# A change to a kernel

A Trainium2 kernel in raw Bass. Each change is traced through the code before it is run; then its result is given, and at the end why.

## The inputs

The reference program's inputs, by name, type and shape:

~~~text
x: float32 [6250, 128]
src: int32 [106250]
dst: int32 [106250]
edge_attr_16: float32 [106250, 16]
L0_gnn_W_self: float32 [128, 128]
L0_gnn_b_self: float32 [128]
L0_gnn_W_s2d: float32 [128, 128]
L0_gnn_b_s2d: float32 [128]
L0_gnn_W_d2s: float32 [128, 128]
L0_gnn_b_d2s: float32 [128]
L1_gnn_W1: float32 [128, 128]
L1_gnn_b1: float32 [128]
L1_gnn_W2: float32 [128, 128]
L1_gnn_b2: float32 [128]
L3_gnn_W0: float32 [144, 128]
L3_gnn_b0: float32 [128]
L3_gnn_W1: float32 [144, 128]
L3_gnn_b1: float32 [128]
L3_gnn_W2: float32 [272, 128]
L3_gnn_b2: float32 [128]
L3_gnn_W3: float32 [400, 128]
L3_gnn_b3: float32 [128]
~~~

## The kernel

This version passes the check below. Parts that the changes do not touch are left out, as marked.

~~~python
from contextlib import ExitStack
import numpy as np
import concourse.bass as bass
from concourse import mybir
N = 6250
E = 106250
D = 128
EDGE_DIM = 16
EC = EDGE_DIM + 1
EPS = 1e-5
P = 128
B = -(-N // P)
NP = B * P
LAST = N - (B - 1) * P
T = 832
FULL = E // T
REST = E - FULL * T
U = 4
G = T // U
ROW = P + 2
K = 7
RING = 4
PAD = NP
ROWS = (B + 1) * P * B
SPARE = (NP + 1) * B + 1
EXACT = 256
# ... lines 27 to 31 left out
ALU = mybir.AluOpType
ACT = mybir.ActivationFunctionType
AX = mybir.AxisListType.X
STEPS = [
# ... lines 36 to 47 left out
NORM_LINKS = 5
POST_LINKS = dict(add_scaled=1, layer0_end=2 + NORM_LINKS, gcn_hidden=2, layer1_end=3 + NORM_LINKS, hop=1,
                  layer2_end=2 + NORM_LINKS, edge0=1, edge1=3, edge2=3, edge3=1)
NORMED_BEFORE = {"layer0_end": B, "layer1_end": 2 * B, "layer2_end": 3 * B}
def post_links(step):
    return POST_LINKS[step["post"]] + (1 if step["xout"] is not None else 0)
def back(j):
    return min(d for d in range(1, K + 1) if (j - d) % K % RING == j % RING)
def plan(wide):
    widths = [1] * K if wide else [2, 2, 2, 1]
    passes, posts, done, generation, used = [], 0, None, 0, 0
    for step in STEPS:
        b0 = 0
        for q, n in enumerate(widths):
            passes.append(dict(step=step, q=q, b0=b0, n=n, done=done, generation=generation, used=used))
            used += B
            if done is not None:
                posts += K * done[2]
            done = (step, b0, n, posts)
            b0 += K * n
        if step["xout"] is not None:
            generation += 1
    return passes, done
def rows_count(g, i, j):
    of = sum(1 for other in range(K) if other % RING == j % RING)
    return i * (16 * of) + 16 * (of * K * g + j // RING + 1)
def split(width):
    return 512 * round(width * 0.55 / 512)
def cuts(width):
    return [(c, min(512, width - c)) for c in range(0, width, 512)]
class Names:
    pass
def build_gnn(nc, a):
    ctx = ExitStack()
    with ctx:
        def sb(name, shape, dt=F32):
            return ctx.enter_context(nc.sbuf_tensor(name, shape, dt))
        def sem(name):
            return ctx.enter_context(nc.semaphore(name))
        m = Names()
        m.wide_of, m.narrow_of = {}, {}
        for into in ("dst", "src"):
            w = nc.dram_tensor(f"counts_into_{into}", (ROWS, P), F32, kind="Internal").ap()
            m.wide_of[into] = w
            m.narrow_of[into] = w.bitcast(BF16).rearrange("r (h c) -> (r h) c", h=2)[0:ROWS, :]
        m.edge_sums_dram = nc.dram_tensor("edge_sums_t", (EC, NP), F32, kind="Internal").ap()
# ... lines 94 to 97 left out
        def part(n):
            cut[0] += n
            assert cut[0] <= arena.shape[1]
            return arena[:, cut[0] - n:cut[0]]
# ... lines 102 to 110 left out
        cut[0] = 0
        m.attr = part(T * EDGE_DIM).rearrange("p (t c) -> p t c", c=EDGE_DIM)
        m.key = part(2 * T).rearrange("p (t w) -> p t w", w=2)
        m.lo = part(T).bitcast(BF16).rearrange("p (t w) -> p t w", w=2)
        m.hi = part(T).bitcast(BF16).rearrange("p (t w) -> p t w", w=2)
        m.zeros = part(NP // 4)
        raw = part(2 * T)
        m.raw = raw.bitcast(I32).rearrange("p (w t) -> p w t", w=2)
        cut[0] -= 2 * T
        m.key_cols = part(2 * U).rearrange("p (j w) -> p j w", w=2)
        m.lo_cols = part(2 * U).rearrange("p (j w) -> p j w", w=2)
        m.hi_cols = part(2 * U).rearrange("p (j w) -> p j w", w=2)
        m.attr_cols = part(U * EDGE_DIM).rearrange("p (j c) -> p j c", c=EDGE_DIM)
        values = part(2 * U * ROW)
        m.values_wide = values.rearrange("p (j w c) -> p j w c", j=U, w=2)
        m.values = values[:, 0:U * ROW].bitcast(BF16).rearrange("p (j w c) -> p j w c", j=U, w=2)
        m.rows_r = sb("rows_r", [P, RING, 2 * K * P], F32R)
        m.staged_r = sb("staged_r", [P, RING, 2, D], F32R)
        m.ident_r = sb("ident_r", [P, P], F32R)
        m.index = sb("index", [P, 2 * U], U32)
        m.diag = sb("diag", [P, 2, 2, P])
        m.same = sb("same", [P, 2, 2, 2, 2 * P], BF16)
        m.cell = sb("cell", [P, 2, 2, 2, ROW], BF16)
        m.mark = sb("mark", [P, 2], I32)
        m.limit = sb("limit", [P, 2, 2, 2])
        m.late = sb("late", [P, 2, 2, 2])
        m.spare_late = sb("spare_late", [P, 2, 2, 2])
        m.late_row = sb("late_row", [P, 2, 2])
        m.node_lo = sb("node_lo", [P, 2, 2, P])
        m.node_hi = sb("node_hi", [P, 2, 2, 2, B], BF16)
        m.weighted = sb("weighted", [P, 2, 2, B, EDGE_DIM])
        m.ident = sb("ident", [P, P])
        m.ones = sb("ones", [P, P])
        m.iota = sb("iota", [P, P])
        m.iota_i = sb("iota_i", [P, P], I32)
        m.spare_i = sb("spare_i", [P, 2], I32)
        m.spare = sb("spare", [P, 2, 4])
# ... lines 148 to 158 left out
        m.scale = {k: sb(k, [P, B]) for k in ("inv_dst", "inv_src", "half_inv_dst", "half_inv_src",
                                              "dis_dst", "dis_src", "dis2_src")}
# ... lines 161 to 176 left out
        psum = ctx.enter_context(nc.psum_tensor("psum", [P, 8, 512], F32))
        m.acc = psum[:, 0:4, :].rearrange("p b n -> p (b n)")
        m.product = psum[:, 4, :]
        m.hist_dst = [psum[:, 0, 0:(B - B // 2) * EDGE_DIM], psum[:, 1, 0:(B // 2) * EDGE_DIM]]
        m.hist_banks = [psum[:, 0, :], psum[:, 1, :]]
        m.edges_of = [psum[:, 1, 512 - 2 * B:512 - B], psum[:, 1, 512 - B:512]]
        m.joined = [psum[:, 2 + j, 0:2 * ROW].rearrange("p (w c) -> p w c", w=2) for j in range(2)]
        m.key_row = [psum[:, 4 + q, :].rearrange("p (w c) -> p w c", w=2) for q in range(2)]
        m.edge_row = psum[:, 6, :]
        s = Names()
        s.edges_in = sem("edges_in")
        s.cols_own = sem("cols_own")
        s.blocks = sem("blocks")
        s.lo = sem("lo")
        s.cell = sem("cell")
        s.most = sem("most")
        s.most_row = sem("most_row")
        s.zeroed = sem("zeroed")
        s.landed = sem("landed")
        s.var = sem("var")
        s.std = sem("std")
        s.degree = sem("degree")
        s.root = sem("root")
        s.attr_in = sem("attr_in")
        s.x_in = sem("x_in")
        s.weights_in = sem("weights_in")
        s.consts = sem("consts")
        s.pads = sem("pads")
        s.zeros_set = sem("zeros_set")
        s.cols = sem("cols")
        s.diag = sem("diag")
        s.key_row = sem("key_row")
        s.same = sem("same")
        s.indexed = sem("indexed")
        s.joined = sem("joined")
        s.valued = sem("valued")
        s.hist_in = sem("hist_in")
        s.hist = sem("hist")
        s.flag_ready = sem("flag_ready")
        s.chain = sem("chain")
        s.pre_v = sem("pre_v")
        s.pre_t = sem("pre_t")
        s.pre_vt = sem("pre_vt")
        s.pre_done = sem("pre_done")
        s.edge_blk = sem("edge_blk")
        s.edge_t = sem("edge_t")
        s.edge_out = sem("edge_out")
        s.edge_stored = sem("edge_stored")
        s.into_dst = sem("into_dst")
        s.into_src = sem("into_src")
        s.wide_dst = sem("wide_dst")
        s.wide_src = sem("wide_src")
        s.used = sem("used")
        s.cast_act = sem("cast_act")
# ... lines 231 to 241 left out
        s.out_stored = sem("out_stored")
        s.ticks_pe = sem("ticks_pe")
        s.ticks_act = sem("ticks_act")
        s.ticks_dve = sem("ticks_dve")
# ... lines 246 to 254 left out
def hold(eng, sem, value, ticks):
    eng.wait_ge(sem, value)
    eng.sem_inc(ticks, 1)
def rows_of(m, into, wide):
    flat = (m.wide_of if wide else m.narrow_of)[into]
    return flat.rearrange("(n b) c -> n (b c)", b=B)
def sync_program(nc, block, a, m, s):
    @block.sync
    def _(sp):
# ... lines 264 to 276 left out
        for n in range(4):
            sp.dma_start(m.w_edge[0:EDGE_DIM, n, :], a.w_edge[n]).then_inc(s.weights_in, 16)
            sp.dma_start(m.w_edge[EDGE_DIM:EC, n, :], a.b_edge[n].rearrange("(o d) -> o d", o=1)).then_inc(
                s.weights_in, 16)
        for n in range(3):
            sp.dma_start(m.bias0[0:1, n, :], a.bias0[n].rearrange("(o d) -> o d", o=1)).then_inc(s.weights_in, 16)
        for n in range(2):
            sp.dma_start(m.bias1[:, n, :], a.bias1[n].rearrange("(o d) -> o d", o=1).broadcast_to([P, D])).then_inc(
                s.weights_in, 16)
        sp.wait_ge(s.pads, 3)
        whole = T * EDGE_DIM
        attr = m.attr.rearrange("p t c -> p (t c)")
        source = a.edge_attr.rearrange("e c -> (e c)")
        for p0, p1 in ((0, 112), (112, FULL)):
            sp.dma_start(attr[p0:p1, :], source[p0 * whole:p1 * whole].rearrange("(p t) -> p t", t=whole)).then_inc(
                s.attr_in, 16)
        sp.dma_start(attr[FULL:FULL + 1, 0:REST * EDGE_DIM],
# ... lines 294 to 299 left out
        wide = sp.value_load(m.flag[0:1, 0:1])
# ... lines 301 to 309 left out
def fill_zeros(sp, m, s, wide):
    zeros = m.zeros if wide else m.zeros.bitcast(BF16)
    n = zeros.shape[1]
    for into in ("dst", "src"):
        rows = rows_of(m, into, wide)
        with sp.Fori(0, B) as b:
            for c in range(0, NP, n):
                sp.dma_start(rows[bass.ds(b * P, P), c:c + n], zeros).then_inc(s.zeroed, 16)
def stream_rows(sp, a, m, s, wide):
    passes, _ = plan(wide)
# ... lines 320 to 324 left out
    for g, ps in enumerate(passes):
        rows = rows_of(m, ps["step"]["into"], wide)
        width = ps["n"] * K * P
        with sp.Fori(0, K) as i:
            for j in range(K):
# ... lines 330 to 335 left out
                sp.dma_start(ring[:, j % RING, 0:width],
                             rows[bass.ds(i * (K * P) + j * P, P), ps["b0"] * P:ps["b0"] * P + width]).then_inc(
                                 s.rows_in[j % RING], 16)
    sp.wait_ge(s.final, B)
# ... lines 340 to 342 left out
def pool_program(nc, block, a, m, s):
    @block.gpsimd
    def _(pool):
        pool.memset(m.raw, PAD).then_inc(s.pads, 1)
        pool.memset(m.x[:, B - 1, :], 0.0).then_inc(s.pads, 1)
        pool.memset(m.attr[:, REST:T, :], 0.0).then_inc(s.pads, 1)
        pool.iota(m.iota_i[:, :], pattern=[[1, P]], base=0, channel_multiplier=0).then_inc(s.consts, 1)
        pool.iota(m.spare_i[:, :], pattern=[[P, 2]], base=SPARE, channel_multiplier=1).then_inc(s.consts, 1)
        pool.iota(m.mark[:, 0:1], pattern=[[0, 1]], base=190 << 23, channel_multiplier=-(1 << 23)).then_inc(
            s.consts, 1)
        pool.iota(m.mark[:, 1:2], pattern=[[0, 1]], base=191 << 23, channel_multiplier=-(1 << 23)).then_inc(
            s.consts, 1)
        pool.memset(m.cell[:, :, :, :, P:ROW], 0.0).then_inc(s.consts, 1)
        pool.memset(m.limit[:, :, :, :], 0.0).then_inc(s.consts, 1)
        pool.memset(m.ones[:, :], 1.0).then_inc(s.consts, 1)
        pool.memset(m.nought[:, :], 0.0).then_inc(s.consts, 1)
        pool.memset(m.eps[:, :], EPS).then_inc(s.consts, 1)
# ... lines 360 to 363 left out
        pool.wait_ge(s.consts, 11)
        pool.tensor_copy(m.ident_r[:, :], m.ident[:, :]).then_inc(s.consts, 1)
        pool.sem_inc(s.landed, 2)
        add_edges(pool, m, s, False)
        pool.wait_ge(s.flag_ready, 1)
        wide = pool.value_load(m.flag[0:1, 0:1])
# ... lines 370 to 374 left out
def add_edges(pool, m, s, wide):
    values = m.values_wide if wide else m.values
    done = (s.wide_dst, s.wide_src) if wide else (s.into_dst, s.into_src)
    flat = m.wide_of if wide else m.narrow_of
    before = T if wide else 0
    zeros = m.zeros if wide else m.zeros.bitcast(BF16)
    n = zeros.shape[1]
    spare = 16 * (NP // n)
# ... lines 383 to 390 left out
    with pool.Fori(0, G) as g:
        for q in range(2):
            hold(pool, s.valued, g * U + (before + 2 * q + 4), s.ticks_pool)
            hold(pool, s.indexed, g * 2 + (before // 2 + q + 1), s.ticks_pool)
            for w, into in enumerate(("dst", "src")):
# ... lines 396 to 398 left out
                for j in (2 * q, 2 * q + 1):
                    pool.indirect_dma_start(
                        out=flat[into], out_offset=bass.IndirectOffsetOnAxis(ap=m.index[:, 2 * j + w:2 * j + w + 1], axis=0),
                        in_=values[:, j, w, 0:P], in_offset=None, compute_op=ALU.add).then_inc(done[w], 16)
def feed_blocks(pool, m, s, wide):
    passes, last = plan(wide)
    def feed(done, i, p):
        _, b0, n, posts = done
        hold(pool, s.product_ready, i * n + (posts + p + 1), s.ticks_pool)
        pool.dma_start(m.edge_slot[:, :], m.edge_sums_dram[:, bass.ds(i * (n * P) + (b0 + p) * P, P)]).then_inc(
            s.edge_ready, 16)
    def stage(ps, i, j):
        slot, used = j % RING, ps["used"]
        hold(pool, s.table_ready, i * K + (ps["generation"] * B + j + 1), s.ticks_pool)
        hold(pool, s.used, i * K + (used + K - back(j) + j + 1), s.ticks_pool)
        block = one(m.table[ps["step"]["xin"]], i * K + j)
        if wide:
            pool.tensor_copy(m.staged_wide[:, slot, :], block).then_inc(s.staged, 1)
        else:
            pool.tensor_copy(m.staged_r[:, slot, 0, :], block).then_inc(s.halved, 1)
            hold(pool, s.halved, i * K + (used + j + 1), s.ticks_pool)
            pool.tensor_tensor(m.staged_r[:, slot, 1, :], block, m.staged_r[:, slot, 0, :].bitcast(F32),
                               op=ALU.subtract).then_inc(s.staged, 1)
# ... lines 422 to 433 left out
def product_at(n):
    return [0, 3][0:n]
def finish_at(n):
    return [3, 6][0:n]
def scalar_program(nc, block, a, m, s):
    @block.scalar
    def _(act):
        act.wait_ge(s.consts, 12)
        act.sem_inc(s.valued, 2)
        with act.Fori(0, B) as b:
            deviation(nc, act, m, s, b)
            hold(act, s.pre_t, b + 1, s.ticks_act)
            nc.scalar.copy(m.vt[:, :], m.product[:, 0:P]).then_inc(s.pre_vt, 1)
        spread_keys(nc, act, m, s, False)
        act.wait_ge(s.degree, 2)
        for end in ("dst", "src"):
            nc.scalar.activation(m.root[end][:, :], m.scale[f"dis_{end}"][:, :], ACT.Sqrt, bias=m.nil[:, :]).then_inc(
                s.root, 1)
        with act.Fori(0, B) as b:
            hold(act, s.edge_t, b + 1, s.ticks_act)
            nc.scalar.copy(m.edge_sums_t[:, bass.ds(b * P, P)], m.edge_row[0:EC, 0:P]).then_inc(s.edge_out, 1)
        act.wait_ge(s.flag_ready, 1)
        wide = act.value_load(m.flag[0:1, 0:1])
# ... lines 457 to 460 left out
            hand_over_sums(nc, act, m, s, True)
        with act.Else():
            hand_over_sums(nc, act, m, s, False)
def deviation(nc, act, m, s, index):
    hold(act, s.var, index + 1, s.ticks_act)
    nc.scalar.activation(m.std[:, :], m.meanvar[:, 1:2], ACT.Sqrt, bias=m.eps[:, :]).then_inc(s.std, 1)
def spread_keys(nc, act, m, s, wide):
    values = m.values_wide if wide else m.values
    t0 = T if wide else 0
    with act.Fori(0, T // U) as g:
        hold(act, s.cols, g + (t0 // U + 1), s.ticks_act)
        for j in range(U):
            if j >= 2:
                hold(act, s.key_row, g * U + (t0 + j - 1), s.ticks_act)
            for w in range(2):
                last = nc.scalar.activation(m.diag[:, j % 2, w, :], m.ident[:, :], ACT.Copy,
                                            scale=m.key_cols[:, j, w:w + 1])
            last.then_inc(s.diag, 1)
        for q in range(2):
            if not wide:
                hold(act, s.cell, g * 2 + (t0 // 2 + q + 1), s.ticks_act)
                nc.scalar.copy(m.node_lo[:, q, :, :], m.cell[:, q, :, 0, 0:P]).then_inc(s.lo, 1)
            hold(act, s.landed, g * 2 + (t0 // 2 + q + 2), s.ticks_act)
            for tile in range(2):
                j = 2 * q + tile
                hold(act, s.joined, g * U + (t0 + j + 5), s.ticks_act)
                nc.scalar.copy(values[:, j, :, :], m.joined[tile]).then_inc(s.valued, 1)
def hand_over_sums(nc, act, m, s, wide):
    passes, last = plan(wide)
    evacuated = [0, 0]
    def slot(done, i, p):
        _, b0, n, posts = done
        hold(act, s.product_ready, i * n + (posts + p + 1), s.ticks_act)
        nc.scalar.copy(m.sums_slot[:, :], m.sums_t[:, bass.ds(i * (n * P) + p * P, P)]).then_inc(s.slot_ready, 1)
    def root(done, i, p):
        step, b0, n, _ = done
        if step["post"] in NORMED_BEFORE:
            deviation(nc, act, m, s, i * n + (b0 + p + NORMED_BEFORE[step["post"]]))
    for g, ps in enumerate(passes):
        done, width = ps["done"], ps["n"] * K * P
        n = done[2] if done else 0
        act.wait_ge(s.evac_act, evacuated[0]) if g else None
        act.wait_ge(s.evac_dve, evacuated[1]) if g else None
        if not (wide and done is None):
            with act.Fori(0, K) as i:
                for j in range(K):
                    if not wide:
                        cast(act, m, s, ps, g, i, j, width, False, s.ticks_act)
                    if done and j in finish_at(n):
                        root(done, i, finish_at(n).index(j))
                    if done and j in product_at(n):
                        slot(done, i, product_at(n).index(j))
        act.wait_ge(s.used, K + ps["used"] + B)
        for c, (at, size) in enumerate(cuts(width)):
            if c % 2 == 0:
                nc.scalar.copy(m.sums_t[:, at:at + size], m.acc[:, at:at + size]).then_inc(s.evac_act, 1)
            evacuated[c % 2] += 1
    act.wait_ge(s.evac_act, evacuated[0])
    act.wait_ge(s.evac_dve, evacuated[1])
    with act.Fori(0, K) as i:
        for p in range(last[2]):
            slot(last, i, p)
            root(last, i, p)
def cast(eng, m, s, ps, g, i, j, width, by_vector, ticks):
    slot = j % RING
    hold(eng, s.rows_in[slot], rows_count(g, i, j), ticks)
    hold(eng, s.used, i * K + (ps["used"] + K - back(j) + j + 1), ticks)
    at = split(width)
    if by_vector:
        eng.tensor_copy(m.rows_r[:, slot, at:width], m.ring_narrow[:, slot, at:width]).then_inc(s.cast_dve, 1)
    else:
        eng.copy(m.rows_r[:, slot, 0:at], m.ring_narrow[:, slot, 0:at]).then_inc(s.cast_act, 1)
class Chain:
    def __init__(self, dve, sem):
        self.dve, self.sem, self.base, self.at, self.turn, self.each = dve, sem, 0, 0, None, 0
    def enter(self, turn, each):
        self.turn, self.each, self.at = turn, each, 0
    def leave(self, rounds):
        assert self.at == self.each, (self.at, self.each)
        self.base += rounds * self.each
        self.turn = None
    def link(self, instruction):
        instruction.then_inc(self.sem, 1)
        if self.turn is None:
            self.base += 1
            self.dve.wait_ge(self.sem, self.base)
        else:
            self.at += 1
            self.dve.wait_ge(self.sem, self.turn * self.each + (self.base + self.at))
def one(tensor, b):
    return tensor[:, bass.ds(b, 1), :].rearrange("p o d -> p (o d)")
def normalize(nc, dve, chain, m, s, index, scale=None):
    v = nc.vector
    chain.link(v.bn_stats(m.stats[:, :], m.xn[:, :]))
# ... lines 555 to 565 left out
def write_table(nc, dve, chain, m, s, table, b):
    chain.link(nc.vector.tensor_scalar(one(m.table[table], b), m.v[:, :], 1.0, None, op0=ALU.mult))
    dve.sem_inc(s.table_ready, 1)
def vector_program(nc, block, a, m, s):
    @block.vector
    def _(dve):
        v = nc.vector
        chain = Chain(dve, s.chain)
# ... lines 574 to 586 left out
        chain.link(v.tensor_single_scalar(whole, m.raw, P - 1, op=ALU.bitwise_and))
        chain.link(v.tensor_copy(m.lo.rearrange("p t w -> p w t"), whole))
        chain.link(v.tensor_single_scalar(whole, m.raw, 7, op=ALU.logical_shift_right))
        chain.link(v.tensor_copy(m.hi.rearrange("p t w -> p w t"), whole))
        for w in range(2):
            chain.link(v.scalar_tensor_tensor(m.key[:, :, w], m.hi[:, :, 1 - w], float(P), m.lo[:, :, 1 - w],
                                              op0=ALU.mult, op1=ALU.add))
            chain.link(v.scalar_tensor_tensor(m.key[:, :, w], m.key[:, :, w], float(B), m.hi[:, :, w],
                                              op0=ALU.mult, op1=ALU.add))
        dve.wait_ge(s.x_in, 4 * 16)
        dve.wait_ge(s.weights_in, 25 * 16)
        chain.link(v.tensor_tensor(m.bias0_sum[:, :], m.bias0[:, 1, :], m.bias0[:, 2, :], op=ALU.add))
        chain.link(v.scalar_tensor_tensor(m.bias0_sum[:, :], m.bias0_sum[:, :], 0.5, m.bias0[:, 0, :],
                                          op0=ALU.mult, op1=ALU.add))
        with dve.Fori(0, B) as b:
            chain.enter(b, 1 + NORM_LINKS + 1 + 1)
            chain.link(v.tensor_scalar(m.xn[:, :], one(m.x, b), 1.0, None, op0=ALU.mult))
            normalize(nc, dve, chain, m, s, b)
            dve.sem_inc(s.pre_v, 1)
            write_table(nc, dve, chain, m, s, 0, b)
            hold(dve, s.pre_done, b + 1, s.ticks_dve)
            chain.link(v.tensor_tensor(one(m.x, b), m.product[:, 0:D], one(m.x, b), op=ALU.add))
        chain.leave(B)
        dve.wait_ge(s.attr_in, 3 * 16)
        index_edges(nc, dve, chain, m, s, False)
        dve.wait_ge(s.hist, T // 2 + 2)
        half = B - B // 2
        for (b0, b1), sums in zip(((0, half), (half, B)), m.hist_dst):
            chain.link(v.tensor_copy(m.edge_sums[:, b0:b1, 0:EDGE_DIM], sums.rearrange("p (b c) -> p b c", c=EDGE_DIM)))
        chain.link(v.tensor_copy(m.edge_sums[:, :, EDGE_DIM], m.edges_of[0]))
        chain.link(v.tensor_copy(m.n_src[:, :], m.edges_of[1]))
        n_dst = m.edge_sums[:, :, EDGE_DIM]
        for end, n in (("dst", n_dst), ("src", m.n_src[:, :])):
            inv, half_inv = m.scale[f"inv_{end}"][:, :], m.scale[f"half_inv_{end}"][:, :]
            chain.link(v.tensor_scalar(inv, n, 1.0, None, op0=ALU.max))
            chain.link(v.reciprocal(inv, inv))
            chain.link(v.tensor_scalar(half_inv, inv, 0.5, None, op0=ALU.mult))
            chain.link(v.tensor_scalar(m.scale[f"dis_{end}"][:, :], n, 1.0, None, op0=ALU.add))
            dve.sem_inc(s.degree, 1)
        dve.wait_ge(s.root, 2)
        for end in ("dst", "src"):
            chain.link(v.reciprocal(m.scale[f"dis_{end}"][:, :], m.root[end][:, :]))
        chain.link(v.tensor_tensor(m.scale["dis2_src"][:, :], m.scale["dis_src"][:, :], m.scale["dis_src"][:, :],
                                   op=ALU.mult))
        chain.link(v.tensor_reduce(out=m.most[:, 0:1], in_=n_dst, axis=AX, op=ALU.max))
        chain.link(v.tensor_reduce(out=m.most[:, 1:2], in_=m.n_src[:, :], axis=AX, op=ALU.max))
        v.tensor_tensor(m.most[:, 2:3], m.most[:, 0:1], m.most[:, 1:2], op=ALU.max).then_inc(s.most, 1)
        dve.wait_ge(s.most_row, 1)
        chain.link(v.tensor_reduce(out=m.rstd[0:1, 0:1], in_=m.product[0:1, 0:P], axis=AX, op=ALU.max))
        v.tensor_scalar(m.flag[0:1, 0:1], m.rstd[0:1, 0:1], float(EXACT), None, op0=ALU.is_gt).then_inc(
            s.flag_ready, 1)
        with dve.Fori(0, B) as b:
            v.tensor_scalar(m.edge_block[:, :], one(m.edge_sums, b), 1.0, None, op0=ALU.mult).then_inc(s.edge_blk, 1)
            hold(dve, s.edge_out, b + 1, s.ticks_dve)
        dve.wait_ge(s.flag_ready, 1)
        wide = dve.value_load(m.flag[0:1, 0:1])
        before = chain.base
# ... lines 644 to 648 left out
            index_edges(nc, dve, chain, m, s, True)
            finish_blocks(nc, dve, chain, m, s, True)
        with dve.Else():
            chain.base = before
            finish_blocks(nc, dve, chain, m, s, False)
def index_edges(nc, dve, chain, m, s, wide):
    v = nc.vector
    t0 = T if wide else 0
    values = m.values_wide if wide else m.values
    with dve.Fori(0, G) as g:
        chain.enter(g, 8)
        v.tensor_scalar(m.hi_cols, m.hi[:, bass.ds(g * U, U), :], 1.0, None, op0=ALU.mult).then_inc(s.cols_own, 1)
        v.tensor_scalar(m.lo_cols, m.lo[:, bass.ds(g * U, U), :], 1.0, None, op0=ALU.mult).then_inc(s.cols_own, 1)
        v.tensor_scalar(m.attr_cols, m.attr[:, bass.ds(g * U, U), :], 1.0, None, op0=ALU.mult).then_inc(s.cols_own, 1)
        v.tensor_scalar(m.key_cols, m.key[:, bass.ds(g * U, U), :], 1.0, None, op0=ALU.mult).then_inc(s.cols, 1)
        hold(dve, s.cols, g + (t0 // U + 1), s.ticks_dve)
        hold(dve, s.cols_own, g * 3 + (3 * t0 // U + 3), s.ticks_dve)
        def cells(q):
            hold(dve, s.joined, g * U + (t0 + 2 * q + 2), s.ticks_dve)
            if not wide:
                hold(dve, s.hist, g * 2 + (q + 1), s.ticks_dve)
            v.tensor_tensor(m.cell[:, q, :, :, 0:P],
                            m.iota[:, :].unsqueeze(1).unsqueeze(1).broadcast_to([P, 2, 2, P]),
                            m.lo_cols[:, 2 * q:2 * q + 2, :].unsqueeze(3).broadcast_to([P, 2, 2, P]),
                            op=ALU.is_equal).then_inc(s.cell, 1)
            if not wide:
                v.tensor_tensor(m.node_hi[:, q, :, :, :],
                                m.iota[:, 0:B].unsqueeze(1).unsqueeze(1).broadcast_to([P, 2, 2, B]),
                                m.hi_cols[:, 2 * q:2 * q + 2, :].unsqueeze(3).broadcast_to([P, 2, 2, B]),
                                op=ALU.is_equal).then_inc(s.blocks, 1)
        def weigh(q):
            hold(dve, s.blocks, g * 2 + (q + 1), s.ticks_dve)
            v.tensor_tensor(m.weighted[:, q, :, :, :],
                            m.attr_cols[:, 2 * q:2 * q + 2, :].unsqueeze(2).broadcast_to([P, 2, B, EDGE_DIM]),
                            m.node_hi[:, q, :, 0, :].unsqueeze(3).broadcast_to([P, 2, B, EDGE_DIM]),
                            op=ALU.mult).then_inc(s.hist_in, 1)
        def compare(q):
            hold(dve, s.key_row, g * U + (t0 + 2 * q + 2), s.ticks_dve)
            for tile in range(2):
                v.tensor_tensor(m.same[:, q, tile, :, :], m.key_row[q],
                                m.key_cols[:, 2 * q + tile, :].unsqueeze(2).broadcast_to([P, 2, 2 * P]),
                                op=ALU.is_equal).then_inc(s.same, 1)
        def index(q):
            pair = slice(2 * q, 2 * q + 2)
            hold(dve, s.valued, g * U + (t0 + 2 * q + 4), s.ticks_dve)
            chain.link(v.tensor_tensor(m.late[:, :, :, :], values[:, pair, :, P:ROW], m.limit[:, :, :, :],
                                       op=ALU.is_gt))
            chain.link(v.tensor_tensor(m.spare_late[:, :, :, :], m.late[:, :, :, :],
                                       m.spare[:, :, :].rearrange("p t (w c) -> p t w c", w=2), op=ALU.mult))
            chain.link(v.tensor_tensor(m.late_row[:, :, :], m.spare_late[:, :, :, 0], m.spare_late[:, :, :, 1],
                                       op=ALU.max))
            chain.link(v.tensor_tensor(m.index[:, 4 * q:4 * q + 4].rearrange("p (j w) -> p j w", w=2),
                                       m.late_row[:, :, :], m.key_cols[:, pair, :], op=ALU.max))
            dve.sem_inc(s.indexed, 1)
        cells(0)
        if not wide:
            weigh(0)
        compare(0)
        cells(1)
        compare(1)
        index(0)
        if not wide:
            weigh(1)
        index(1)
    chain.leave(G)
def finish_blocks(nc, dve, chain, m, s, wide):
    passes, last = plan(wide)
    def finish(done, i, p):
        step, b0, n, posts = done
        normed = NORMED_BEFORE.get(step["post"], 0)
        hold(dve, s.product_ready, i * n + (posts + p + 2), s.ticks_dve)
        finish_block(nc, dve, chain, m, s, step, i * n + (b0 + p), i * n + (b0 + p + normed))
    for g, ps in enumerate(passes):
        done, width = ps["done"], ps["n"] * K * P
        n = done[2] if done else 0
        if not (wide and done is None):
            with dve.Fori(0, K) as i:
                chain.enter(i, post_links(done[0]) * n if done else 0)
                for j in range(K):
                    if not wide:
                        cast(dve, m, s, ps, g, i, j, width, True, s.ticks_dve)
                    if done and j in finish_at(n):
                        finish(done, i, finish_at(n).index(j))
            chain.leave(K)
        dve.wait_ge(s.used, K + ps["used"] + B)
        for c, (at, size) in enumerate(cuts(width)):
            if c % 2:
                nc.vector.tensor_copy(m.sums_t[:, at:at + size], m.acc[:, at:at + size]).then_inc(s.evac_dve, 1)
    with dve.Fori(0, K) as i:
        chain.enter(i, post_links(last[0]) * last[2])
        for p in range(last[2]):
            finish(last, i, p)
    chain.leave(K)
def finish_block(nc, dve, chain, m, s, step, b, normed):
# ... lines 743 to 745 left out
    part = [m.product[:, D * n:D * (n + 1)] for n in range(3)]
    def by(name):
        return m.scale[name][:, bass.ds(b, 1)]
    def read():
        dve.sem_inc(s.product_read, 1)
# ... lines 751 to 775 left out
        chain.link(v.tensor_scalar(one(m.carry, b), part[1], 1.0, None, op0=ALU.mult))
# ... lines 777 to 783 left out
    elif post == "edge3":
        chain.link(v.scalar_tensor_tensor(x, part[0], by("inv_dst"), x, op0=ALU.mult, op1=ALU.add))
        read()
        dve.sem_inc(s.final, 1)
    if step["xout"] is not None:
        write_table(nc, dve, chain, m, s, step["xout"], b)
def tensor_program(nc, block, a, m, s):
    @block.tensor
    def _(pe):
        mm = nc.tensor.matmul
        pe.wait_ge(s.consts, 12)
        pe.wait_ge(s.weights_in, 25 * 16)
        with pe.Fori(0, B) as b:
            hold(pe, s.pre_v, b + 1, s.ticks_pe)
            mm(m.product[:, 0:P], m.v[:, :], m.ident[:, :], start=True, stop=True).then_inc(s.pre_t, 1)
            hold(pe, s.pre_vt, b + 1, s.ticks_pe)
            mm(m.product[:, 0:D], m.vt[:, :], m.w_self[:, :], start=True, stop=False)
            mm(m.product[:, 0:D], m.ones[0:1, :], m.bias0_sum[:, :], start=False, stop=True).then_inc(s.pre_done, 1)
        for bank in m.hist_banks:
            empty(mm, m, bank)
        pe.sem_inc(s.joined, 4)
        pe.sem_inc(s.hist, 2)
        join_edges(nc, pe, m, s, False)
        pe.wait_ge(s.most, 1)
        mm(m.product[0:1, 0:P], m.most[:, 2:3], m.ident[:, :], start=True, stop=True).then_inc(s.most_row, 1)
        with pe.Fori(0, B) as b:
            hold(pe, s.edge_blk, b + 1, s.ticks_pe)
            mm(m.edge_row[0:EC, 0:P], m.edge_block[:, :], m.ident[:, :], start=True, stop=True).then_inc(s.edge_t, 1)
        pe.sem_inc(s.used, K)
        pe.sem_inc(s.cast_act, K)
        pe.sem_inc(s.cast_dve, K)
        pe.sem_inc(s.product_ready, 1)
        pe.sem_inc(s.product_read, 1)
        pe.wait_ge(s.flag_ready, 1)
        wide = pe.value_load(m.flag[0:1, 0:1])
        with pe.If(wide == 1):
            join_edges(nc, pe, m, s, True)
            multiply(nc, pe, m, s, True)
        with pe.Else():
            multiply(nc, pe, m, s, False)
def empty(mm, m, bank):
    mm(bank[:, 0:2], m.nought[:, :], m.nought[:, 0:2], start=True, stop=True, skip_group_check=True)
def join_edges(nc, pe, m, s, wide):
    mm = nc.tensor.matmul
    t0 = T if wide else 0
    with pe.Fori(0, T // U) as g:
        for j in range(U):
            hold(pe, s.diag, g * U + (t0 + j + 1), s.ticks_pe)
            mm(m.key_row[j // 2][:, :, (j % 2) * P:(j % 2 + 1) * P], m.ones[:, :], m.diag[:, j % 2, :, :],
               start=True, stop=True).then_inc(s.key_row, 1)
        for q in range(2):
            hold(pe, s.cell, g * 2 + (t0 // 2 + q + 1), s.ticks_pe)
            hold(pe, s.same, g * U + (t0 + 2 * q + 2), s.ticks_pe)
            for tile in range(2):
                hold(pe, s.valued, g * U + (t0 + 2 * q + tile + 1), s.ticks_pe)
                for w in range(2):
                    for of in range(2):
                        last = mm(m.joined[tile][:, w, :], m.same[:, q, of, w, tile * P:(tile + 1) * P],
                                  m.cell[:, q, of, w, :], start=(of == 0), stop=(of == 1))
                last.then_inc(s.joined, 1)
            if not wide:
                hold(pe, s.lo, g * 2 + (q + 1), s.ticks_pe)
                hold(pe, s.hist_in, g * 2 + (q + 1), s.ticks_pe)
                half = (B - B // 2) * EDGE_DIM
                for tile in range(2):
                    for w in range(2):
                        mm(m.edges_of[w], m.cell[:, q, tile, w, 0:P], m.node_hi[:, q, tile, w, :], start=False,
                           stop=True, skip_group_check=True)
                    flat = m.weighted[:, q, tile, :, :].rearrange("p b c -> p (b c)")
                    mm(m.hist_dst[0], m.node_lo[:, q, tile, :], flat[:, 0:half], start=False, stop=True,
                       skip_group_check=True)
                    last = mm(m.hist_dst[1], m.node_lo[:, q, tile, :], flat[:, half:B * EDGE_DIM], start=False,
                              stop=True, skip_group_check=True)
                last.then_inc(s.hist, 1)
def multiply(nc, pe, m, s, wide):
    mm = nc.tensor.matmul
    passes, last = plan(wide)
    evacuated = [0, 0]
    def product(done, i, p):
        step, _, n, posts = done
        index = i * n + (posts + p)
        wide_w = len(step["w"]) * D
        if step["w"] == ("ident",):
            w = m.ident[:, :]
        else:
            first = m.w_at[step["w"][0]]
            w = m.w[:, first:first + len(step["w"]), :].rearrange("p n d -> p (n d)")
        hold(pe, s.slot_ready, index + 1, s.ticks_pe)
        hold(pe, s.product_read, index + 1, s.ticks_pe)
        edge = step.get("edge")
        done_ = mm(m.product[:, 0:wide_w], m.sums_slot[:, :], w, start=True, stop=edge is None)
        if edge:
            fed = posts - EDGE_POSTS_BEFORE
            hold(pe, s.edge_ready, i * (16 * n) + 16 * (fed + p + 1), s.ticks_pe)
            done_ = mm(m.product[:, 0:D], m.edge_slot[:, :], m.w_edge[:, int(edge[1]), :], start=False, stop=True)
        done_.then_inc(s.product_ready, 1)
    for g, ps in enumerate(passes):
# ... lines 881 to 923 left out
EDGE_POSTS_BEFORE = B * next(n for n, step in enumerate(STEPS) if "edge" in step)
_INS = ["x", "src", "dst", "edge_attr_16", "L0_gnn_W_self", "L0_gnn_b_self", "L0_gnn_W_s2d", "L0_gnn_b_s2d",
# ... lines 926 to 941 left out
def kernel(**inputs):
# ... lines 943 to 946 left out
    for name in _INS:
        array = np.ascontiguousarray(inputs[name])
        arrays[f"in_{name}_dram"] = array
        t[name] = nc.dram_tensor(f"in_{name}_dram", array.shape, mybir.dt.from_np(array.dtype),
                                 kind="ExternalInput").ap()
    t["out"] = nc.dram_tensor("out_0_dram", (N, D), F32, kind="ExternalOutput").ap()
# ... lines 953 to 956 left out
~~~

## The check

Each version is built for the chip and then run in the instruction-level simulator with its race detector on. The run must end, and the outputs must be finite and agree with the reference within bounds. A version can fail by a data race, a semaphore race, a deadlock, NaN or inf, wrong values, a read of memory that it has not written, or a refusal by the build. The simulator fills memory that was never written with NaN and refuses most reads of bytes that still belong to an earlier tile. The race detector takes semaphore waits and drains, with what follows from them, as order. Queue order serves between TensorE's matmuls and transposes, except in the row-tile case below; on another engine it does not order a compute instruction's write after an earlier compute instruction's read, whatever the distance. It also counts as data races, when nothing orders them, two engines on one PSUM bank and 32-partition quadrant, reads included; two matmuls from different row tiles of one tiling mode into one bank and quadrant; and two Pool instructions in which different Q7 cores both read or both write the same 16 partitions, the cores being counted from each operand's start partition. A wait on an engine's compute instruction covers its earlier compute instructions. Most reads of SBUF or PSUM bytes last written under another tensor's name are refused, padding included.

## Change 1, to the kernel above

~~~diff
--- before.py
+++ after.py
@@ -117,10 +117,6 @@
         raw = part(2 * T)
         m.raw = raw.bitcast(I32).rearrange("p (w t) -> p w t", w=2)
         cut[0] -= 2 * T
-        m.key_cols = part(2 * U).rearrange("p (j w) -> p j w", w=2)
-        m.lo_cols = part(2 * U).rearrange("p (j w) -> p j w", w=2)
-        m.hi_cols = part(2 * U).rearrange("p (j w) -> p j w", w=2)
-        m.attr_cols = part(U * EDGE_DIM).rearrange("p (j c) -> p j c", c=EDGE_DIM)
         values = part(2 * U * ROW)
         m.values_wide = values.rearrange("p (j w c) -> p j w c", j=U, w=2)
         m.values = values[:, 0:U * ROW].bitcast(BF16).rearrange("p (j w c) -> p j w c", j=U, w=2)
@@ -185,7 +181,6 @@
         m.edge_row = psum[:, 6, :]
         s = Names()
         s.edges_in = sem("edges_in")
-        s.cols_own = sem("cols_own")
         s.blocks = sem("blocks")
         s.lo = sem("lo")
         s.cell = sem("cell")
@@ -203,7 +198,6 @@
         s.consts = sem("consts")
         s.pads = sem("pads")
         s.zeros_set = sem("zeros_set")
-        s.cols = sem("cols")
         s.diag = sem("diag")
         s.key_row = sem("key_row")
         s.same = sem("same")
@@ -467,24 +461,30 @@
 def spread_keys(nc, act, m, s, wide):
     values = m.values_wide if wide else m.values
     t0 = T if wide else 0
-    with act.Fori(0, T // U) as g:
-        hold(act, s.cols, g + (t0 // U + 1), s.ticks_act)
-        for j in range(U):
-            if j >= 2:
-                hold(act, s.key_row, g * U + (t0 + j - 1), s.ticks_act)
+    def diagonals(g, q):
+        for tile in range(2):
+            hold(act, s.key_row, g * U + (t0 + 2 * q + tile + 1), s.ticks_act)
             for w in range(2):
-                last = nc.scalar.activation(m.diag[:, j % 2, w, :], m.ident[:, :], ACT.Copy,
-                                            scale=m.key_cols[:, j, w:w + 1])
+                last = nc.scalar.activation(m.diag[:, tile, w, :], m.ident[:, :], ACT.Copy,
+                                            scale=m.key[:, bass.ds(g * U + (2 * q + tile), 1), w])
             last.then_inc(s.diag, 1)
+    def take(g, q):
+        if not wide:
+            hold(act, s.cell, g * 2 + (q + 1), s.ticks_act)
+            nc.scalar.copy(m.node_lo[:, q, :, :], m.cell[:, q, :, 0, 0:P]).then_inc(s.lo, 1)
+        hold(act, s.landed, g * 2 + (t0 // 2 + q + 2), s.ticks_act)
+        for tile in range(2):
+            j = 2 * q + tile
+            hold(act, s.joined, g * U + (t0 + j + 5), s.ticks_act)
+            nc.scalar.copy(values[:, j, :, :], m.joined[tile]).then_inc(s.valued, 1)
+    diagonals(0, 0)
+    diagonals(0, 1)
+    with act.Fori(0, G - 1) as g:
         for q in range(2):
-            if not wide:
-                hold(act, s.cell, g * 2 + (t0 // 2 + q + 1), s.ticks_act)
-                nc.scalar.copy(m.node_lo[:, q, :, :], m.cell[:, q, :, 0, 0:P]).then_inc(s.lo, 1)
-            hold(act, s.landed, g * 2 + (t0 // 2 + q + 2), s.ticks_act)
-            for tile in range(2):
-                j = 2 * q + tile
-                hold(act, s.joined, g * U + (t0 + j + 5), s.ticks_act)
-                nc.scalar.copy(values[:, j, :, :], m.joined[tile]).then_inc(s.valued, 1)
+            diagonals(g, q + 2)
+            take(g, q)
+    take(G - 1, 0)
+    take(G - 1, 1)
 def hand_over_sums(nc, act, m, s, wide):
     passes, last = plan(wide)
     evacuated = [0, 0]
@@ -655,62 +655,61 @@
     v = nc.vector
     t0 = T if wide else 0
     values = m.values_wide if wide else m.values
-    with dve.Fori(0, G) as g:
+    def cells(g, q):
+        hold(dve, s.joined, g * U + (t0 + 2 * q + 2), s.ticks_dve)
+        if not wide:
+            hold(dve, s.hist, g * 2 + (q + 1), s.ticks_dve)
+        tiles = bass.ds(g * U + 2 * q, 2)
+        v.tensor_tensor(m.cell[:, q % 2, :, :, 0:P],
+                        m.iota[:, :].unsqueeze(1).unsqueeze(1).broadcast_to([P, 2, 2, P]),
+                        m.lo[:, tiles, :].unsqueeze(3).broadcast_to([P, 2, 2, P]),
+                        op=ALU.is_equal).then_inc(s.cell, 1)
+        if not wide:
+            v.tensor_tensor(m.node_hi[:, q % 2, :, :, :],
+                            m.iota[:, 0:B].unsqueeze(1).unsqueeze(1).broadcast_to([P, 2, 2, B]),
+                            m.hi[:, tiles, :].unsqueeze(3).broadcast_to([P, 2, 2, B]),
+                            op=ALU.is_equal).then_inc(s.blocks, 1)
+    def compare(g, q):
+        hold(dve, s.key_row, g * U + (t0 + 2 * q + 4), s.ticks_dve)
+        for tile in range(2):
+            v.tensor_tensor(m.same[:, q % 2, tile, :, :], m.key_row[q % 2],
+                            m.key[:, bass.ds(g * U + (2 * q + tile), 1), :].rearrange("p o w -> p (o w)").unsqueeze(
+                                2).broadcast_to([P, 2, 2 * P]),
+                            op=ALU.is_equal).then_inc(s.same, 1)
+    def weigh(g, q):
+        hold(dve, s.blocks, g * 2 + (q + 1), s.ticks_dve)
+        v.tensor_tensor(m.weighted[:, q % 2, :, :, :],
+                        m.attr[:, bass.ds(g * U + 2 * q, 2), :].unsqueeze(2).broadcast_to([P, 2, B, EDGE_DIM]),
+                        m.node_hi[:, q % 2, :, 0, :].unsqueeze(3).broadcast_to([P, 2, B, EDGE_DIM]),
+                        op=ALU.mult).then_inc(s.hist_in, 1)
+    def begin(g, q):
+        cells(g, q)
+        compare(g, q)
+        if not wide:
+            weigh(g, q)
+    def index(g, q):
+        pair = slice(2 * q, 2 * q + 2)
+        hold(dve, s.valued, g * U + (t0 + 2 * q + 4), s.ticks_dve)
+        chain.link(v.tensor_tensor(m.late[:, :, :, :], values[:, pair, :, P:ROW], m.limit[:, :, :, :],
+                                   op=ALU.is_gt))
+        chain.link(v.tensor_tensor(m.spare_late[:, :, :, :], m.late[:, :, :, :],
+                                   m.spare[:, :, :].rearrange("p t (w c) -> p t w c", w=2), op=ALU.mult))
+        chain.link(v.tensor_tensor(m.late_row[:, :, :], m.spare_late[:, :, :, 0], m.spare_late[:, :, :, 1],
+                                   op=ALU.max))
+        chain.link(v.tensor_tensor(m.index[:, 4 * q:4 * q + 4].rearrange("p (j w) -> p j w", w=2),
+                                   m.late_row[:, :, :], m.key[:, bass.ds(g * U + 2 * q, 2), :], op=ALU.max))
+        dve.sem_inc(s.indexed, 1)
+    begin(0, 0)
+    with dve.Fori(0, G - 1) as g:
         chain.enter(g, 8)
-        v.tensor_scalar(m.hi_cols, m.hi[:, bass.ds(g * U, U), :], 1.0, None, op0=ALU.mult).then_inc(s.cols_own, 1)
-        v.tensor_scalar(m.lo_cols, m.lo[:, bass.ds(g * U, U), :], 1.0, None, op0=ALU.mult).then_inc(s.cols_own, 1)
-        v.tensor_scalar(m.attr_cols, m.attr[:, bass.ds(g * U, U), :], 1.0, None, op0=ALU.mult).then_inc(s.cols_own, 1)
-        v.tensor_scalar(m.key_cols, m.key[:, bass.ds(g * U, U), :], 1.0, None, op0=ALU.mult).then_inc(s.cols, 1)
-        hold(dve, s.cols, g + (t0 // U + 1), s.ticks_dve)
-        hold(dve, s.cols_own, g * 3 + (3 * t0 // U + 3), s.ticks_dve)
-        def cells(q):
-            hold(dve, s.joined, g * U + (t0 + 2 * q + 2), s.ticks_dve)
-            if not wide:
-                hold(dve, s.hist, g * 2 + (q + 1), s.ticks_dve)
-            v.tensor_tensor(m.cell[:, q, :, :, 0:P],
-                            m.iota[:, :].unsqueeze(1).unsqueeze(1).broadcast_to([P, 2, 2, P]),
-                            m.lo_cols[:, 2 * q:2 * q + 2, :].unsqueeze(3).broadcast_to([P, 2, 2, P]),
-                            op=ALU.is_equal).then_inc(s.cell, 1)
-            if not wide:
-                v.tensor_tensor(m.node_hi[:, q, :, :, :],
-                                m.iota[:, 0:B].unsqueeze(1).unsqueeze(1).broadcast_to([P, 2, 2, B]),
-                                m.hi_cols[:, 2 * q:2 * q + 2, :].unsqueeze(3).broadcast_to([P, 2, 2, B]),
-                                op=ALU.is_equal).then_inc(s.blocks, 1)
-        def weigh(q):
-            hold(dve, s.blocks, g * 2 + (q + 1), s.ticks_dve)
-            v.tensor_tensor(m.weighted[:, q, :, :, :],
-                            m.attr_cols[:, 2 * q:2 * q + 2, :].unsqueeze(2).broadcast_to([P, 2, B, EDGE_DIM]),
-                            m.node_hi[:, q, :, 0, :].unsqueeze(3).broadcast_to([P, 2, B, EDGE_DIM]),
-                            op=ALU.mult).then_inc(s.hist_in, 1)
-        def compare(q):
-            hold(dve, s.key_row, g * U + (t0 + 2 * q + 2), s.ticks_dve)
-            for tile in range(2):
-                v.tensor_tensor(m.same[:, q, tile, :, :], m.key_row[q],
-                                m.key_cols[:, 2 * q + tile, :].unsqueeze(2).broadcast_to([P, 2, 2 * P]),
-                                op=ALU.is_equal).then_inc(s.same, 1)
-        def index(q):
-            pair = slice(2 * q, 2 * q + 2)
-            hold(dve, s.valued, g * U + (t0 + 2 * q + 4), s.ticks_dve)
-            chain.link(v.tensor_tensor(m.late[:, :, :, :], values[:, pair, :, P:ROW], m.limit[:, :, :, :],
-                                       op=ALU.is_gt))
-            chain.link(v.tensor_tensor(m.spare_late[:, :, :, :], m.late[:, :, :, :],
-                                       m.spare[:, :, :].rearrange("p t (w c) -> p t w c", w=2), op=ALU.mult))
-            chain.link(v.tensor_tensor(m.late_row[:, :, :], m.spare_late[:, :, :, 0], m.spare_late[:, :, :, 1],
-                                       op=ALU.max))
-            chain.link(v.tensor_tensor(m.index[:, 4 * q:4 * q + 4].rearrange("p (j w) -> p j w", w=2),
-                                       m.late_row[:, :, :], m.key_cols[:, pair, :], op=ALU.max))
-            dve.sem_inc(s.indexed, 1)
-        cells(0)
-        if not wide:
-            weigh(0)
-        compare(0)
-        cells(1)
-        compare(1)
-        index(0)
-        if not wide:
-            weigh(1)
-        index(1)
-    chain.leave(G)
+        begin(g, 1)
+        index(g, 0)
+        begin(g, 2)
+        index(g, 1)
+    chain.leave(G - 1)
+    begin(G - 1, 1)
+    index(G - 1, 0)
+    index(G - 1, 1)
 def finish_blocks(nc, dve, chain, m, s, wide):
     passes, last = plan(wide)
     def finish(done, i, p):
@@ -803,6 +802,7 @@
             empty(mm, m, bank)
         pe.sem_inc(s.joined, 4)
         pe.sem_inc(s.hist, 2)
+        pe.sem_inc(s.key_row, 2)
         join_edges(nc, pe, m, s, False)
         pe.wait_ge(s.most, 1)
         mm(m.product[0:1, 0:P], m.most[:, 2:3], m.ident[:, :], start=True, stop=True).then_inc(s.most_row, 1)
@@ -826,35 +826,48 @@
 def join_edges(nc, pe, m, s, wide):
     mm = nc.tensor.matmul
     t0 = T if wide else 0
-    with pe.Fori(0, T // U) as g:
-        for j in range(U):
-            hold(pe, s.diag, g * U + (t0 + j + 1), s.ticks_pe)
-            mm(m.key_row[j // 2][:, :, (j % 2) * P:(j % 2 + 1) * P], m.ones[:, :], m.diag[:, j % 2, :, :],
+    def spread(g, q):
+        for tile in range(2):
+            hold(pe, s.diag, g * U + (t0 + 2 * q + tile + 1), s.ticks_pe)
+            mm(m.key_row[q % 2][:, :, tile * P:(tile + 1) * P], m.ones[:, :], m.diag[:, tile, :, :],
                start=True, stop=True).then_inc(s.key_row, 1)
+    def join(g, q):
+        hold(pe, s.cell, g * 2 + (t0 // 2 + q + 1), s.ticks_pe)
+        hold(pe, s.same, g * U + (t0 + 2 * q + 2), s.ticks_pe)
+        for tile in range(2):
+            hold(pe, s.valued, g * U + (t0 + 2 * q + tile + 1), s.ticks_pe)
+            for w in range(2):
+                for of in range(2):
+                    last = mm(m.joined[tile][:, w, :], m.same[:, q, of, w, tile * P:(tile + 1) * P],
+                              m.cell[:, q, of, w, :], start=(of == 0), stop=(of == 1))
+            last.then_inc(s.joined, 1)
+    def add_up(g, q):
+        hold(pe, s.lo, g * 2 + (q + 1), s.ticks_pe)
+        hold(pe, s.hist_in, g * 2 + (q + 1), s.ticks_pe)
+        half = (B - B // 2) * EDGE_DIM
+        for tile in range(2):
+            for w in range(2):
+                mm(m.edges_of[w], m.cell[:, q, tile, w, 0:P], m.node_hi[:, q, tile, w, :], start=False,
+                   stop=True, skip_group_check=True)
+            flat = m.weighted[:, q, tile, :, :].rearrange("p b c -> p (b c)")
+            mm(m.hist_dst[0], m.node_lo[:, q, tile, :], flat[:, 0:half], start=False, stop=True,
+               skip_group_check=True)
+            last = mm(m.hist_dst[1], m.node_lo[:, q, tile, :], flat[:, half:B * EDGE_DIM], start=False,
+                      stop=True, skip_group_check=True)
+        last.then_inc(s.hist, 1)
+    def pair(g, q, ahead):
+        join(g, q)
+        if ahead:
+            spread(g, q + 2)
+        if not wide:
+            add_up(g, q)
+    spread(0, 0)
+    spread(0, 1)
+    with pe.Fori(0, G - 1) as g:
         for q in range(2):
-            hold(pe, s.cell, g * 2 + (t0 // 2 + q + 1), s.ticks_pe)
-            hold(pe, s.same, g * U + (t0 + 2 * q + 2), s.ticks_pe)
-            for tile in range(2):
-                hold(pe, s.valued, g * U + (t0 + 2 * q + tile + 1), s.ticks_pe)
-                for w in range(2):
-                    for of in range(2):
-                        last = mm(m.joined[tile][:, w, :], m.same[:, q, of, w, tile * P:(tile + 1) * P],
-                                  m.cell[:, q, of, w, :], start=(of == 0), stop=(of == 1))
-                last.then_inc(s.joined, 1)
-            if not wide:
-                hold(pe, s.lo, g * 2 + (q + 1), s.ticks_pe)
-                hold(pe, s.hist_in, g * 2 + (q + 1), s.ticks_pe)
-                half = (B - B // 2) * EDGE_DIM
-                for tile in range(2):
-                    for w in range(2):
-                        mm(m.edges_of[w], m.cell[:, q, tile, w, 0:P], m.node_hi[:, q, tile, w, :], start=False,
-                           stop=True, skip_group_check=True)
-                    flat = m.weighted[:, q, tile, :, :].rearrange("p b c -> p (b c)")
-                    mm(m.hist_dst[0], m.node_lo[:, q, tile, :], flat[:, 0:half], start=False, stop=True,
-                       skip_group_check=True)
-                    last = mm(m.hist_dst[1], m.node_lo[:, q, tile, :], flat[:, half:B * EDGE_DIM], start=False,
-                              stop=True, skip_group_check=True)
-                last.then_inc(s.hist, 1)
+            pair(g, q, True)
+    pair(G - 1, 0, False)
+    pair(G - 1, 1, False)
 def multiply(nc, pe, m, s, wide):
     mm = nc.tensor.matmul
     passes, last = plan(wide)
~~~

### Trace

1. Hunks in order.
 - Arena: `key_cols`, `lo_cols`, `hi_cols` and `attr_cols` go (8+8+8+64 = 88 floats); `values` moves 88 floats down, onto the start of `raw`.
 - Semaphores `cols_own` and `cols` go.
 - `spread_keys`: split into `diagonals` and `take`; two diagonal pairs run ahead; the scale comes from `m.key`; the hold on `cols` is gone.
 - `index_edges`: `begin` and `index`, with one pair ahead, reading `m.lo`, `m.hi`, `m.key`, `m.attr` directly; chain trips are G-1 plus an epilogue.
 - `tensor_program`: `pe.sem_inc(s.key_row, 2)`.
 - `join_edges`: `spread` runs two pairs ahead into `key_row[q % 2]` (PSUM banks 4, 5); `join` and `add_up` follow.

2. Arena. `values` takes 2*4*130 = 1040 floats inside the 1664 of `raw`. Usage does not grow. `raw` is last read by the chained `m.hi` conversion, and `chain.link` waits on it. The first `values` write, in `take(0,0)`, waits on `s.cell`, which the vector engine increments much later. Closed.

3. `diag` and `key_row` counts, n being the tile number. `diagonals` holds `key_row >= n+1`; the count starts at 2. Tiles 0 and 1 need 1 and 2, which the `sem_inc` meets; tile 2 needs 3, that is, spread of tile 0 done, so `diag[0]` is free. A middle trip, g=100, q=2, tile 0: n=404, needs 405, that is, spreads through 402. Last, n=831: 832. The total is 834, and the wide round starts with t0=832, needing 833 and 834, both met. The slots are guarded.

4. `compare(g,q)` holds `key_row >= g*4+2q+4`: pair 0 needs 4, both tiles spread. Pair 2's spread into bank 4 comes after `join(g,0)`, whose hold on `same` reaches 2 only once pair 0's compare has read bank 4. Bank reuse inside the loop closes.

5. `cells` for pair k holds `joined >= 2k+2`, initial 4: pair 2 needs 6, so join of pair 0 is done. `hist >= k+1`, initial 2: pair 2 needs 3, `add_up` of pair 0. So `cell[0]`, `same[0]`, `node_hi[0]` and `weighted[0]` are free. `node_lo` is rewritten after `s.cell` of the same pair, which already follows that `hist`. Closed.

6. Does the order deadlock? PE: spread 0, spread 1, join 0, spread 2, add_up 0, join 1. Scalar: diagonals 0, 1, 2, then take 0, diagonals 3, take 1. Vector: begin 0, begin 1, index 0, begin 2, index 1. Diagonals 2 need only spread 1, in the PE prologue. Join 0 needs begin 0 and the initial `valued` of 2. Take 0 needs joined 5 and 6, and `landed` 2, all available. Join 1 needs begin 1 and take 0. Begin 2 needs spread 2 and add_up 0, and the latter needs take 0 and weigh 0. Take 2 needs `landed` 4, hence index 0, which stands before begin 2. No cycle appears. At the tail, `begin(G-1,1)` takes pair 415, `pair(G-1,...)` omits spreads, and all 832 tiles are counted.

7. Chain. The loop enters with 8 links, `leave(G - 1)` adds 207*8, and the last two `index` calls run with `turn` None, adding 8. The total is 208*8 as before. Closed.

8. `m.key` is now read by the scalar engine. Who orders that after the vector's writes? The `key` writes are chained, then the pre-phase runs; `dve.sem_inc(s.pre_v, 1)` leads through the PE's hold to `pre_t`, which the scalar engine holds before each `vt` copy. The writes are covered. The operand is fp32, [P,1], in SBUF, as the Trainium skill on the Scalar engine allows for a scale. `m.attr` is read after `dve.wait_ge(s.attr_in, 3 * 16)`. Closed.

9. The removed `hold(act, s.cols, ...)` also carried something else: the vector engine issued `key_cols` only after its pre-phase loop. What did that order? `m.product = psum[:, 4, :]` and `m.key_row[0]` is also `psum[:, 4, :]`. The vector's last pre-phase instruction reads it:
`chain.link(v.tensor_tensor(one(m.x, b), m.product[:, 0:D], one(m.x, b), op=ALU.add))`
with b = B-1 = 48, after `pre_done` reaches 49.

10. The new first write of bank 4 after `pre_done` 49 is `spread(0,0)`, a matmul to `m.key_row[0][:, :, 0:P]`. Its wait is `hold(pe, s.diag, 1, ...)`. Diag 1 comes from `diagonals(0,0)`, which holds `key_row >= 1`, met by `pe.sem_inc(s.key_row, 2)`. Before that, the scalar engine's latest hold was `pre_t` 49 in the pre-phase, which precedes the vector's final add. The PE's latest vector wait is `pre_v` 49, incremented before that add too, and `pre_vt` 49 comes from the scalar engine.

11. Does another line on that path wait for the add? On the PE between `pre_done` 49 and `spread(0,0)` stand the two `empty` matmuls (banks 0 and 1) and four `sem_inc` lines. None waits. On the scalar engine, after the `vt` loop, `spread_keys` begins at once. `diagonals(0,0)` needs no later vector result. The first scalar wait on later vector work is `s.cell` in `take`, and the first such PE wait is `s.cell` in `join(0,0)`, both after the spreads.

12. In earlier trips b < 48 the same read is safe, because `pre_v` b+2 follows the chained add. Only the final trip is open. Before the change, `cols` >= 1 followed that add's chain wait, so diag 1 implied it was complete.

13. The conflict is a TensorE write against a VectorE read of bank 4, same 128 partitions, overlapping columns. The Trainium skill's PSUM page says that hardware does not arbitrate such accesses and that engines need semaphore guarding per bank and quadrant. No guard exists, so the ordering is absent on every schedule.

14. Wide round: the vector's reduce of `m.product` precedes `flag_ready`, on which the PE and the scalar engine both wait, so bank 4 is safe there. `most_row` itself follows `pe.wait_ge(s.most, 1)`, behind every compare. Lines left out of `vector_program` and `add_edges` do not lie on the path of step 11.

15. Weighing: buffers, counts and queue order of the new pipeline hold up; the one fault is the lost order between the pre-phase's last read of bank 4 and the first spread into it. It is met early, before any value is wrong, and does not depend on the schedule for a detector that goes by waits. The forecast is a data race.

Verdict before the run: it fails with a data race (chance of passing: 5 in 100).

### Result

The version failed with a data race.

~~~text
PsumBankConflict: PSUM bank conflict (core 0): DVE READ(psum) and the earlier PE WRITE(psum) both use PSUM bank 4, partitions 0-31, and nothing orders them: the earlier instruction is PE instruction #150 and engine DVE is only synchronized with PE instructions through #147.
Prior Instruction I-45443 :  PE Matmult out=[dt.float32@psum_set+2048:[[4096, 128], [256, 2], [1, 128]]] in=[dt.float32@diag_set:[[512, 128], [1, 256]], dt.float32@ones_set:[[128, 128], [1, 128]]] start_tensor_calc=True stop_tensor_calc=True tile_size=(128, 128) tile_position=(0, 0)  update:S[key_row]++1
Current Instruction I-35106 : DVE TensorTensor out=[dt.float32@x_set:R[DVE_tmp_35063][[6272, 128], [1, 128]]] in=[dt.float32@psum_set+2048:[[4096, 128], [1, 128]], dt.float32@x_set:R[DVE_tmp_35063][[6272, 128], [1, 128]]] op=AluOpType.add  update:S[chain]++1
~~~

## Trying a fix

Steps 9 to 11 found this. PE #147 is the 49th trip's third matmul, #148 and #149 are the two `empty` calls, and #150 is `spread(0, 0)` into bank 4. DVE I-35106 is the pre-phase add reading `m.product`. The PE needs a wait on that add.

~~~diff
--- before.py
+++ after.py
@@ -608,4 +608,5 @@
             chain.link(v.tensor_tensor(one(m.x, b), m.product[:, 0:D], one(m.x, b), op=ALU.add))
         chain.leave(B)
+        dve.sem_inc(s.pre_v, 1)
         dve.wait_ge(s.attr_in, 3 * 16)
         index_edges(nc, dve, chain, m, s, False)
@@ -804,4 +805,5 @@
         pe.sem_inc(s.hist, 2)
         pe.sem_inc(s.key_row, 2)
+        pe.wait_ge(s.pre_v, B + 1)
         join_edges(nc, pe, m, s, False)
         pe.wait_ge(s.most, 1)
~~~

The 50th increment of `pre_v` follows the chain wait on the last add, and the PE takes it before any spread, so bank 4 is free. The increment is ordered after the 49 that the loop's holds count, so no semaphore race follows. The vector's pre-phase needs nothing from the PE past `pre_done` 49, so no deadlock. The remaining risk is a second fault in the new pipeline, hidden by this early stop; the recounted slots and counts show none. Chance of passing: 88 in 100.

The patched version passed the check.

The run confirms that the added order removes the reported conflict and that the check met no second fault behind it; it was in the simulator, not on a chip, and the text of the result does not show whether the wide round ran. The patch cures the fault. The PE waits only before `spread(0, 0)`, while `diagonals(0, 0)` may still run beside the last add, so the pipeline stays whole. A scalar hold on `pre_v` ahead of `diagonals(0, 0)` would also order it, but would make those copies wait for the last add too.

## Why change 1 failed

The deciding rule is the check's: two engines on one PSUM bank and quadrant need an order. The Trainium skill's PSUM page asks for the same guard. In the original kernel the vector engine raised `cols` only after its pre-phase, and `hold(act, s.cols, ...)` passed that order on to `diag` and the PE. By that page a chip would be harmed when the accesses overlap: a collision error and wrong data.

The trace in hindsight. Steps 9, 10, 12 and 13, which hold, decided it together with step 11's conclusion. Step 11 is false in a count: "four `sem_inc` lines" should be three, `joined`, `hist` and `key_row`; none of them waits, so its conclusion stands. Step 2 is loose on one line: the last read of `raw` is the chained shift `v.tensor_single_scalar(whole, m.raw, 7, ...)`, while the copy into `m.hi` reads `whole`; both are chained, so its conclusion stands. Step 6's "Take 2 needs `landed` 4, hence index 0" rests on left-out lines of `add_edges`, since no printed line raises `landed` past the initial 2. If those lines raise it once per pair, which the scalar engine's counts suggest, then 4 is reached in the Pool engine's second pair, behind its printed hold on `indexed` 2, so take 2 needs index 1 as well, which stands after begin 2. Begin 2 and index 1 do not wait for take 2, so there is still no cycle. The patched version keeps that pipeline and its counts, which settles the doubts on deadlock, chain totals and the moved `values` for what the simulator ran only. No second fault was named.

To carry over. When a copy and its semaphore are removed so that an engine can run ahead, list every buffer and PSUM bank that the old wait also guarded, and check the last read of the preceding phase against the first write of the new prologue.
